# A change to a kernel

A Trainium2 kernel in raw Bass. Each change is traced through the code before it is run; then its result is given, and at the end why.

## The inputs

From the reference program:

~~~python
kernel_name = 'mk_macaron_d1_jaxref_r8_7b21a2'
_drawn_inputs = setup_inputs
def setup_inputs(seed: int=0):
    np.random.seed(seed)
    _w = jnp.asarray
    def _L0_attn_setup():
        import jax, jax.numpy as jnp
        import numpy as np
        HIDDEN = 256
        N_HEADS = 16
        N_KV_HEADS = 4
        HEAD_DIM = 128
        THETA = 10000.0
        MASK_NEG = -2.3819763e+38
        def apply_rotary_emb(x, theta=THETA):
            B, S, H, D = x.shape
            half = D // 2
            freqs = 1.0 / theta ** (jnp.arange(0, D, 2, dtype=jnp.float32) / D)
            ang = jnp.arange(S, dtype=jnp.float32)[:, None] * freqs[None, :]
            cos = jnp.cos(ang)[None, :, None, :]
            sin = jnp.sin(ang)[None, :, None, :]
            xf = x.astype(jnp.float32)
            x1, x2 = (xf[..., :half], xf[..., half:])
            real = x1 * cos - x2 * sin
            imag = x1 * sin + x2 * cos
            return jnp.concatenate([real, imag], axis=-1).astype(x.dtype)
        key = jax.random.key(seed)
        k1, k2, k3 = jax.random.split(key, 3)
        B, S = (2, 256)
        lim_qkv = 1.0 / np.sqrt(HIDDEN)
        lim_o = 1.0 / np.sqrt(N_HEADS * HEAD_DIM)
        x = jax.random.normal(k1, (B, S, HIDDEN), dtype=jnp.float32)
        Wqkv = jax.random.uniform(k2, (HIDDEN, (N_HEADS + 2 * N_KV_HEADS) * HEAD_DIM), minval=-lim_qkv, maxval=lim_qkv, dtype=jnp.float32)
        Wo = jax.random.uniform(k3, (N_HEADS * HEAD_DIM, HIDDEN), minval=-lim_o, maxval=lim_o, dtype=jnp.float32)
        return {'x': x, 'Wqkv': Wqkv, 'Wo': Wo}
    _L0_attn_in = _L0_attn_setup()
    def _L0_ffn_setup():
        import jax, jax.numpy as jnp
        import numpy as np
        B, T, D, F, E, K = (2, 128, 256, 96, 16, 2)
        key = jax.random.key(seed)
        k0, k1, k2, k3, k4 = jax.random.split(key, 5)
        scale = 0.02
        return {'x': jax.random.normal(k0, (B, T, D), dtype=jnp.float32), 'router_w': jax.random.normal(k1, (D, E), dtype=jnp.float32) * scale, 'gate_w': jax.random.normal(k2, (E, D, F), dtype=jnp.float32) * scale, 'up_w': jax.random.normal(k3, (E, D, F), dtype=jnp.float32) * scale, 'down_w': jax.random.normal(k4, (E, F, D), dtype=jnp.float32) * scale}
    _L0_ffn_in = _L0_ffn_setup()
    _d = {'L0_attn_x': _L0_attn_in['x'], 'L0_attn_Wqkv': _L0_attn_in['Wqkv'], 'L0_attn_Wo': _L0_attn_in['Wo'], 'L0_ffn_router_w': _L0_ffn_in['router_w'], 'L0_ffn_gate_w': _L0_ffn_in['gate_w'], 'L0_ffn_up_w': _L0_ffn_in['up_w'], 'L0_ffn_down_w': _L0_ffn_in['down_w']}
    _x0 = _d['L0_attn_x']
    _d['L0_attn_x'] = jax.random.normal(jax.random.fold_in(jax.random.key(seed), 1), (4, 512, 256), dtype=_x0.dtype)
    del _x0
    return _d
def setup_inputs(seed=0):
    import zlib
    import numpy as np
    out = dict(_drawn_inputs(seed))
    spreads = {}
    factors = {'L0_ffn_router_w': 8.0,
     'L0_ffn_gate_w': 7.789,
     'L0_ffn_up_w': 7.719,
     'L0_ffn_down_w': 7.69}
    for name, (base, spread) in spreads.items():
        noise = np.random.default_rng([zlib.crc32(name.encode()), seed]).standard_normal(out[name].shape)
        drawn = base * np.exp(spread * noise) if base else spread * noise
        out[name] = jnp.asarray(drawn.astype(out[name].dtype))
    for name, factor in factors.items():
        out[name] = (out[name] * factor).astype(out[name].dtype)
    return out
~~~

## The kernel

This version passes the check below. Parts that the changes do not touch are left out, as marked.

~~~python
from contextlib import ExitStack
import concourse.bass as bass
import numpy as np
from concourse import mybir
F32 = mybir.dt.float32
F32R = mybir.dt.float32r
BF16 = mybir.dt.bfloat16
I32 = mybir.dt.int32
ALU = mybir.AluOpType
ACT = mybir.ActivationFunctionType
AX_X = mybir.AxisListType.X
P = 128
EPS = 1e-5
TOP = 3.4028234e38
class Pool:
    def __init__(self, z, p, n, b0, b1, tiles, halves):
# ... lines 17 to 22 left out
        self.ns = z.E - 1 + -(-(2 * self.nt * P - (z.E - 1)) // P)
        self.end = tiles + self.ns
class Sizes:
    def __init__(self, x, wqkv, wo, router, gate):
        self.B, self.S, self.D = x
        self.E, _, self.F = gate
        self.T = self.S // P
        self.K = self.D // P
# ... lines 31 to 37 left out
        self.UA = self.UQ + self.UO
# ... lines 39 to 41 left out
def program(nc, A, z, ctx):
    B, S, D, E, F, T, K, G, KV, N = z.B, z.S, z.D, z.E, z.F, z.T, z.K, z.G, z.KV, z.N
    pools = []
    for n, b0, b1 in ((0, 0, 1), (0, 1, B), (1, 0, B - 1), (1, B - 1, B)):
        before = pools[-1] if pools else None
# ... lines 47 to 50 left out
    def sb(name, shape, dt, at=ctx):
        return at.enter_context(nc.sbuf_tensor("sb_" + name, shape, dt))
    def sem(name):
        return ctx.enter_context(nc.semaphore(name))
# ... lines 55 to 80 left out
    RW = D + 1
# ... lines 82 to 89 left out
    x = sb("x", [P, B, T, D], F32)
    xf = sb("xf", [P, K, S], F32)
    work = sb("work", [P, T * D], F32)
# ... lines 93 to 118 left out
    ps = ctx.enter_context(nc.psum_tensor("ps", [P, 8, 512], F32))
    xs = [nc.dram_tensor(f"xs{n}", (pools[n].pairs + P, RW), F32) for n in range(2)]
    xs += [xs[1], xs[0]]
    ys = [nc.dram_tensor(f"ys{q.p}", (q.ns * P, D), F32) for q in pools]
    RING, XR, FR, GR = 8, 10, 4, 16
    w_in = [sem(f"w_in{n}") for n in range(2)]
    raw_in = [sem(f"raw_in{u}") for u in range(z.UA)]
# ... lines 126 to 129 left out
    w_lo = sem("w_lo")
# ... lines 131 to 167 left out
    y_ps = sem("y_ps")
    y_evac = sem("y_evac")
# ... lines 170 to 198 left out
    SBANK, TBANK, OBANK, WBANK, JBANK = 0, 3, 5, 6, 7
# ... lines 200 to 202 left out
    def tiles_before(k, b=0):
        g, i = divmod(k, T)
# ... lines 205 to 254 left out
    def group_order(engine, g, table=None, first=False):
# ... lines 256 to 277 left out
    def task_count(k, col):
        more, k = divmod(k, UB)
        n = order.index((k, col))
# ... lines 281 to 299 left out
    def rope_slot(col):
        return FIRST.index(col) % 2
# ... lines 302 to 326 left out
    def qkv_w(g, col, k, part):
        at = (col % 2) * D + k * P
        return wA[:, 2 * (3 * g + col // 2) + part, at:at + P]
    def wo_w(g, h, part):
        hq = G * g + h
        at = (hq % 2) * D
        return wA[:, 2 * (z.UQ + hq // 2) + part, at:at + D]
    SCALE = -float(P) ** -0.5
    def mask_slots(n):
        at = (EVEN, ODD)[n] + 3
# ... lines 337 to 343 left out
        return m[:, :, (T - 1 - i) * P // 2:2 * P]
    HP = P // 2
    wF_flat = wF_raw[:].rearrange("p a c -> p (a c)")
    wA_flat = wA_raw[:].rearrange("p a c -> p (a c)")
    GU_AT, DN_AT = (0, 12 * 512), (12 * 512, EVEN * 512)
    def gu_w(n, at, width):
        return (wF_flat, wA_flat)[n][:, bass.ds(at + GU_AT[n], width)]
    def dn_w(n, at, width):
        return wF_flat[0:F, bass.ds(at + DN_AT[n], width)]
    def tile_at(q, s):
        r = s % XR
        if r >= 7:
            return work[:, (r - 7) * RW:(r - 6) * RW]
        flat, base = ((wF_flat, 20 * 512), (wA_flat, 27 * 512))[q.n]
        return flat[:, base + r * RW:base + (r + 1) * RW]
    def rows_of(q):
        if q.p == 2:
            return rowC[:]
        flat, at = (wF_flat, 24 * 512 + q.t0 * RW) if q.n == 0 else (wA_flat, 24 * 512)
        return flat[:, at:at + q.nt * RW].rearrange("p (j c) -> p j c", c=RW)
    def row(q, j):
        return rows_of(q)[:, j, 0:D]
    def a0_row(t):
        return xf[:].rearrange("p k s -> p (k s)")[:, t * D:(t + 1) * D]
    def zeros():
        return wA_flat[:, 24 * 512:24 * 512 + RW]
    ROUTE = [O, O, C, O]
    def plane(q, i):
        flat = ROUTE[q.p]["L"][:] if i == 0 else ROUTE[q.p]["lg"][:, i - 1]
        return flat[:, span(q)[0] * E:span(q)[1] * E].rearrange("p (t e) -> p t e", e=E)
    def per_token(q, name, i):
        return ROUTE[q.p][name][:, i, span(q)[0]:span(q)[1]]
    def span(q):
        return 0, q.nt
    def row_weights(q):
        return rows_of(q)[:, :, D:D + 1].rearrange("p j o -> p (j o)")
    def gap(q, i):
        return per_token(q, "lm", (5 if q.p == 0 else 3) + i)
    def onehot(q, i):
        return ROUTE[q.p]["mb"][:, i, 0:q.nt * E]
    def router_w(q, k):
        return ROUTE[q.p]["cf"][:, k * E:(k + 1) * E]
    def falling(q):
        return ROUTE[q.p]["cf"][:, K * E:(K + 1) * E]
    def slot_index(q):
        return ROUTE[q.p]["cf"][:, (K + 1) * E:(K + 1) * E + 1]
    def upper(q):
        return ROUTE[q.p]["cb"][:, 0:P]
    def ones(q):
        return ROUTE[q.p]["cb"][:, P:2 * P]
    def resets(q):
        at = 2 * P if q.nt == MT else 2 * P + MT * E
        return ROUTE[q.p]["cb"][:, at:at + q.nt * E]
    def lx(q, h):
        return lxC[:, 0] if q.p == 2 else wF_raw[:, 34 + (q.halves + h) % 2]
    XBANKS, GUBANKS, HBANK, YBANK, LXBANKS, A0BANKS = (0, 1), (3, 4), 2, 6, (7, 6), (JBANK, OBANK)
    LOGBANKS = (2, 5, None, 5)
    def rank_bank(q):
        return third_bank(RANKS) if q.p == 2 else LOGBANKS[q.p]
    def lx_bank(q, h):
        return LXBANKS[(q.halves + h) % 2] if q.n == 0 else third_bank(h) if q.p == 2 else JBANK
    def logits_at(q, h, halves=1):
        if q.p == 2:
            return ps[:, third_bank(h), 0:2 * E]
        bank = GUBANKS[1] if q.p == 1 else LOGBANKS[q.p]
        return ps[:, bank, 2 * h * E:2 * (h + halves) * E]
    def logits_of(q, h, t):
        bank = third_bank(h) if q.p == 2 else GUBANKS[1] if q.p == 1 else LOGBANKS[q.p]
        at = t * E if q.p == 2 else (2 * h + t) * E
        return ps[:, bank, at:at + P].rearrange("p (o e) -> p o e", e=E)
    def ranks_at(q):
        return ps[:, rank_bank(q), MT * E:MT * E + q.nt * E]
    def counts_at(q):
        return ps[:, rank_bank(q), 2 * MT * E:2 * MT * E + E]
    def copies(q, h):
        return (1, 2, 3 + h, 3 + pools[2].nh)[q.p]
    def x_at(s):
        return ps[:, XBANKS[s % 2], 0:K * P]
    def gu_ps(s):
        return ps[:, GUBANKS[s % 2]]
# ... lines 424 to 430 stand in the diff
    W_LANDED = 16 * (GU_PARTS + DN_PARTS)
    PROJECT_AT = [26, 28, 30, 32, 34, 35, 37]
    def projected_at(i):
        return PROJECT_AT.index(i) if i in PROJECT_AT else None
    BESIDE = {"pe": {-1: [("S", 0, 0), ("S", 0, 1)], 0: [("J", 0, 4)]}, "dve": {0: [("max", 0, 0), ("max", 0, 1)]}}
    def head_of(engine):
        ahead = [item for items in BESIDE.get(engine, {}).values() for item in items]
        return [item for item in group_order(engine, 0) if item[1] >= 0 and item not in ahead]
    def spread(items, extra, start=0.0, end=1.0):
        items = list(items)
        L = len(items)
        at = [int(L * (start + (end - start) * j / max(len(extra), 1))) for j in range(len(extra))]
        for j, (a, e) in enumerate(zip(at, extra)):
            items.insert(a + j, e)
        return items
    SPLIT_LATE = {"act": (0.3, 0.6), "dve": (0.5, 0.8)}
    GATHERS = {(0, 1): range(12, 16), (0, 3): range(16, 20), (0, 4): range(20, 24), (1, 2): range(24, 28),
               (1, 4): range(28, 32)}
    def turn_of(engine, b):
        out = []
        for g in range(1, KV + 1):
            items = group_order(engine, g, first=b == 0)
            if b == 0 and g == 2 and engine == "pool":
                items = spread(items, [("power", 0, 3)], 0.35, 0.4)
            elif b > 0 and g == 1 and engine == "pool":
                items = items + [("power", 0, (4, 6)[b - 1])]
            if g == 3 and b > 0 and engine == "pool":
                items = spread(items, [("power", 0, (5, 7)[b - 1])], 0.65, 0.7)
            if g == 3 and b > 0 and engine == "dve":
                items = spread(spread(items, [("early", b - 1, n) for n in range(4)], 0.05, 0.55),
                               [("early", b - 1, n) for n in (4, 5)], 0.85, 0.9)
            if (b, g) in GATHERS and engine == "pool":
                items = spread(items, [("gather", 0, j) for j in GATHERS[b, g]], 0.0, 0.5 if g == 1 else 1.0)
            if (b, g) == (0, 1) and engine in ("act", "dve"):
                items = spread(items, [("weights", 0, u) for u in range(LATE, z.UA)], *SPLIT_LATE[engine])
            if b == B - 2 and g == KV:
                items = third_pool(engine, g - KV, items)
                if engine == "pool":
                    items = spread(items, [("power", 0, 2 * B)], 0.8, 0.85)
            out += items
        return out
    SECOND = 3
    RESULTS_LEFT = 20
    LEAD, PACED = 9, 13
    EARLY_ROWS = 8
    SHARES = {
        "pe": {},
        "act": {0: [(0, 0.4, range(0, 8))], 1: [(0.13, 0.28, range(12, 16))]},
        "dve": {0: [(0.73, 0.74, range(0, 2)), (0.87, 0.89, range(2, 4)), (0.92, 0.98, range(4, 6))], 1: [(0.48, 0.86, range(12, 19))], 2: [(0.17, 0.51, range(20, 23))]},
        "pool": {2: [(0.29, 1, range(0, 8))], 3: [(0.02, 0.22, range(8, 15))]},
    }
    AFTER = {
        "pe": {0: {"S,1,3": 0, "W,-1,0": 1, "S,2,1": 2, "V,0,0": 3, "T,1,1": 4, "W,0,0": 5, "S,3,0": 6, "W,0,1": 7},
               1: {"T,-1,3": 8, "S,1,1": 9, "V,-1,3": 10, "S,1,3": 11},
               2: {"W,-3,1": 12}},
        "act": {0: {"exp,1,1": 8, "rope_hi,0,0": 9, "exp,2,2": 10, "rope_hi,0,1": 11},
               1: {"exp,0,3": 16, "a_hi,-1,0": 17},
               2: {"a_hi,-2,0": 18}},
        "dve": {0: {"max,2,2": 6, "recip,1,0": 7, "recip,2,0": 8, "x_add2,0,1": 9},
               1: {"pt_lo,-1,3": 10, "pt_lo,0,0": 11},
               2: {"a_lo,-2,0": 19}},
        "pool": {},
    }
    LOGIT_AFTER = [(0, 0, 0), (0, 1, 0), (0, 1, 1), (0, 2, 0), (1, -1, 3), (1, 0, 0), (2, -1, 1)]
    RANKS = len(LOGIT_AFTER) - 1
    def third_bank(h):
        g, i, j = LOGIT_AFTER[h]
        return TBANK + (tiles_before(g * T + i) + j + 1) % 2
    def third_tile(h):
        g, i, j = LOGIT_AFTER[h]
        return (B - 1) * PB + tiles_before(g * T + i) + j
    def third_pool(engine, g, items):
        due = [(int(len(items) * (start + (end - start) * j / len(steps))), n)
               for start, end, steps in SHARES[engine].get(g, []) for j, n in enumerate(steps)]
        out, after = [], AFTER[engine].get(g, {})
        for at, (what, k, n) in enumerate(items):
            out += [("third", 0, step) for place, step in due if place == at]
            out.append((what, k, n))
            step = after.get(f"{what},{k - (g or KV) * T},{n}")
            if step is not None:
                out.append(("third", 0, step))
        return out + [("third", 0, step) for place, step in due if place >= len(items)]
    def tail_of(engine):
        out = []
        for g in range(1, KV):
            items = [i for i in group_order(engine, g, ORDER_LAST if g == KV - 1 else None)
                     if not (i[0] in ("J", "Ja", "Jd") and i[2] < 0) and i[0] != "ln"]
            out += third_pool(engine, g, items)
        return out
    def steps(n):
        first, second = pools[2 * n:2 * n + 2]
        for i in range(-2, first.ns + second.ns + 2):
            q, at = (first, i) if i < first.ns else (second, i - first.ns)
            yield q, at, first.tiles + i
    def has_tile(n, at):
        return pools[2 * n].tiles <= at < pools[2 * n + 1].end
    def pool_of(at):
        return next(q for q in pools if at < q.end)
    def yo(s):
        at = 36 * 512 + (s % RING) * D
        return wA_flat[:, at:at + D]
    def loaded(s):
        return 16 * (s // XR + 1)
    def stored(s):
        return 16 * (s // RING + 1)
    def last_in(r, end):
        return max(s for s in range(end) if s % RING == r)
    LOAD_FROM, SPLIT_FROM, LATE = 1, 9, z.UA - 2
    def split_at(at):
        u, odd = divmod(at - SPLIT_FROM, 2)
        return u if odd == 0 and 0 <= u < LATE else None
    def load_at(at):
        u, odd = divmod(at - LOAD_FROM, 2)
        return u if odd == 0 and 0 <= u < LATE else None
    def pair(n, j):
        if n == 1:
            return divmod(j, 2)
        b, r = divmod(j, 2 * T)
        k, t = divmod(r, T)
        return b * T + t, k
    def gathers_of(q):
        return range(2 * q.t0, 2 * (q.t0 + q.nt))
    def accumulated(k):
        return 16 * (k + 1)
    ADD_FROM = 7
    def gathered(j):
        return wF_flat[:, (j % GR) * D:(j % GR + 1) * D]
    NORMS = [O["rs"][:, :, pools[p].t0:pools[p].t0 + pools[p].nt] for p in (0, 1)] + [rs[:]] * (2 * B - 2)
    NORMS += [C["rs"][:, :, 0:T], O["rs"][:, :, 0:T]]
    NORMS = list(enumerate(NORMS))
    chain = {"n": 0, "norms": 0}
    block = ctx.enter_context(nc.Block())
    def gate_up_weights(engine, n):
        width = E * z.GU // GU_PARTS
        for i in range(GU_PARTS):
            engine.dma_start((wF_flat, wA_flat)[n][:, GU_AT[n] + i * width:GU_AT[n] + (i + 1) * width],
                             A["wgu"][:, i * width:(i + 1) * width]).then_inc(w_in[n], 16)
    def down_weights(engine, n):
        width = E * D // DN_PARTS
        for i in range(DN_PARTS):
            engine.dma_start(wF_flat[0:F, DN_AT[n] + i * width:DN_AT[n] + (i + 1) * width],
                             A["wdn"][:, i * width:(i + 1) * width]).then_inc(w_in[n], 16)
    @block.sync
    def _(sp):
        def router_constants(q):
            sp.dma_start(ROUTE[q.p]["cf"][:], A["cf"]).then_inc(cf_in, 16)
        def rank_constants(q):
            sp.dma_start(ROUTE[q.p]["cb"][:], A["cb"]).then_inc(cb_in, 16)
        def zero_rows(n):
            end = pools[n].pairs
            sp.dma_start(xs[n][end:end + P, :], zeros()).then_inc(zero_out[n], 16)
        def load_tile(q, s):
            at = q.tiles + s
            if s == 0:
                sp.wait_ge(begin_done, q.p + 1)
            first = nc.values_load(begin[s:s + 1, q.p:q.p + 1], engines=[mybir.EngineType.SP], min_val=0, max_val=q.pairs,
                                   skip_runtime_bounds_check_because="the table holds the least of that and a place")
            if s == 0:
                sp.wait_ge(scattered[q.p], 16 * q.nt)
                if q.n == 0:
                    sp.wait_ge(zero_out[q.p], 16)
            if at >= XR:
                sp.wait_ge(y_evac, at - XR + 1)
            sp.dma_start(tile_at(q, at), xs[q.p][bass.ds(first, P), :]).then_inc(xg_in[at % XR], 16)
        def store_tile(q, s):
            at = q.tiles + s
            sp.wait_ge(y_evac, at + 1)
            sp.dma_start(ys[q.p][s * P:(s + 1) * P, :], yo(at)).then_inc(y_out[at % RING], 16)
        def mask(n):
            sp.dma_start(mask_slots(n), A["mask"]).then_inc(mask_in[n], 16)
        def tiles(first, second, then, at):
            loads = [(first, s) for s in range(first.ns)] + [(second, s) for s in range(second.ns)]
            out = 0
            for m, (q, s) in enumerate(loads):
                if m == at:
                    then()
                due = first.ns - RING if m == first.ns else m - XR + 1
                while out < due:
                    store_tile(*loads[out])
                    out += 1
                load_tile(q, s)
            while out < len(loads):
                store_tile(*loads[out])
                out += 1
        for b in range(B):
            sp.dma_start(x[:, b], A["x"][b]).then_inc(x_in[b], 16)
            if b == 0:
                sp.dma_start(ident[:], A["ident"]).then_inc(ident_in, 16)
                router_constants(pools[0])
                rank_constants(pools[0])
        sp.wait_ge(zero_set, 1)
        zero_rows(0)
        zero_rows(1)
        gate_up_weights(sp, 0)
        down_weights(sp, 0)
        tiles(pools[0], pools[1], lambda: mask(0), pools[0].ns + 1)
        mask(1)
        for r in range(RING):
            sp.wait_ge(y_out[r], stored(last_in(r, NFIRST)))
        for u in range(LATE, z.UA):
# ... lines 631 to 639 left out
        sp.wait_ge(wo_done, (G // 2) * ((B - 1) * UB + 2 * T))
        def last_constants():
            sp.wait_ge(pt_done, B * PB)
            router_constants(pools[3])
            rank_constants(pools[3])
        tiles(pools[2], pools[3], last_constants, XR)
        for b in range(B - 1):
            sp.wait_ge(gadd_done, 2 * T * (b + 1))
            sp.dma_start(A["out"][b], x[:, b]).then_inc(out_done, 16)
        for t in range(T):
            sp.wait_ge(gadd_done, 2 * T * (B - 1) + 2 * (t + 1))
            sp.dma_start(A["out"][B - 1][:, t], x[:, B - 1, t]).then_inc(out_done, 16)
        sp.wait_ge(out_done, 16 * (B - 1 + T))
    @block.scalar
    def _(act):
        def load_unit(u):
            if u == z.UQ:
                act.wait_ge(zero_out[0], 16)
                act.wait_ge(zero_out[1], 16)
            act.dma_start(unit(u)[2], A["wattn"][u]).then_inc(raw_in[u], 16)
        def weights(u):
            hi, rest, raw = unit(u)
            act.wait_ge(raw_in[u], 16)
            nc.scalar.activation(hi, raw, ACT.Copy).then_inc(w_hi, 1)
        def normalise(q, j):
            mv_q, rs_q = ROUTE[q.p]["mv"][:, 4], ROUTE[q.p]["rs"][:, 1]
            t = q.t0 + j
            if q.p < 2:
                act.wait_ge(ln_done, 1)
                at = t
            elif j < early.shape[2]:
                act.wait_ge(ln_done, 1 + j // T + 1)
                mv_q, rs_q, at = early[:, 0], early[:, 1], j
            else:
                act.wait_ge(ln_done, B)
                at = j - early.shape[2]
            if q.p == 2:
                act.wait_ge(proj_done, projected(0 if j < EARLY_ROWS else 1))
            nc.scalar.activation(row(q, j), x[:, t // T, t % T], ACT.Identity, bias=mv_q[:, at:at + 1],
                                 scale=rs_q[:, at:at + 1]).then_inc(xn_done[q.p], 1)
        def lx_copy(q, h):
            at = q.halves + h
            act.wait_ge(lt_done, at + 1)
            if at >= 2:
                act.wait_ge(logit_done, at if q.p == 2 else at - 1)
            nc.scalar.activation(lx(q, h), ps[:, lx_bank(q, h)], ACT.Copy).then_inc(lx_done, 1)
        def gap_tanh(q):
            act.wait_ge(gap_done, q.p + 1)
            nc.scalar.activation(gap(q, 1), gap(q, 0), ACT.Tanh, scale=-0.5).then_inc(gtanh_done, 1)
        def xt_copy(s):
            act.wait_ge(xt_ps, s + 1)
            nc.scalar.activation(xT[:, s % 2], x_at(s), ACT.Copy).then_inc(xt_done, 1)
        def silu(s):
            act.wait_ge(gu_done, s + 1)
            nc.scalar.activation(sg[:, s % 2], gu_ps(s)[:, 0:F], ACT.Silu).then_inc(silu_done, 1)
        def h_copy(s):
            act.wait_ge(ht_ps, s + 1)
            if s >= 2:
                act.wait_ge(y_ps, s - 1)
            nc.scalar.activation(hT[0:F, s % 2], h_at(s), ACT.Copy).then_inc(ht_done, 1)
        def first_head(i):
            if i in (24, 25):
                kk = i - 24
                act.wait_ge(a0T_done, 1)
                nc.scalar.activation(xh_at(kk), ps[:, A0BANKS[kk]], ACT.Copy).then_inc(ax_hi, 1)
            r = projected_at(i - 3)
            if r is not None and r <= G:
                rope_hi(0, -1, FIRST[r], counts=first_counts(r))
            r = projected_at(i - 1)
            if r is not None:
                task(0, -1, FIRST[r], counts=first_counts(r))
        def experts(n):
            for q, i, at in steps(n):
                if has_tile(n, at):
                    silu(at)
                if has_tile(n, at + 2) and (n == 0 or i + 2 >= AHEAD or q.p == 3):
                    xt_copy(at + 2)
                if has_tile(n, at - 1):
                    h_copy(at - 1)
                if n == 0 and split_at(at) is not None:
                    weights(split_at(at))
                if q.n == 0 and load_at(at) is not None:
                    load_unit(load_at(at))
                elif at == 0:
                    act.dma_start(cos[:], A["cos"]).then_inc(tab_in, 16)
                elif at == 2:
                    act.dma_start(sin[:], A["sin"]).then_inc(tab_in, 16)
                if q.p == 1:
                    first_head(i)
                    if i == q.ns - 1:
                        nc.scalar.activation(spare[:, 0:1], exponent[:, 0:1], ACT.Exp)
                elif q.p == 2 and i in (7, 8):
                    lx_copy(pools[3], i - 7)
                elif q.p == 2 and i == 17:
                    gap_tanh(pools[3])
        def ax_part(b, kk, n):
            act.wait_ge(proj_done, n + 1)
            nc.scalar.activation(xh_at(kk), ps[:, JBANK], ACT.Copy).then_inc(proj_act, 1)
        def task(b, k, col, counts=None):
            c = counts_of(b, k, col, counts)
            bank = bank_of_task(k, c)
            if col < 0:
                return ax_part(b, -1 - col, c[0])
            g = k // T + 1
            act.wait_ge(proj_done, c[0] + 1)
            if col == VCOL:
                act.wait_ge(rope_sum, c[1] - slot_left(col))
                nc.scalar.activation(ropeB[:, rope_slot(col)], ps[:, bank], ACT.Copy).then_inc(proj_act, 1)
                return
            if col == VALUES:
                if k >= 0:
                    act.wait_ge(pv_done, b * PB + max(tiles_before(g * T - T), 1))
                nc.scalar.activation(v_at(g, 0), ps[:, bank], ACT.Copy).then_inc(proj_act, 1)
                return
            r = c[1]
            if r >= 2:
                act.wait_ge(rope_sum, r - slot_left(col))
            act.wait_ge(proj_dve, c[2] + 1)
            scale = 1.0 if col == KCOL else SCALE
            slot = rope_slot(col)
            nc.scalar.activation(ropeB[0:HP, slot], ps[HP:P, bank], ACT.Copy, scale=scale)
            nc.scalar.activation(ropeB[HP:P, slot], ps[0:HP, bank], ACT.Copy, scale=scale).then_inc(proj_act, 1)
        def rope_hi(b, k, col, counts=None):
            c = counts_of(b, k, col, counts)
            g = k // T + 1
            act.wait_ge(rope_sum, c[1] + 1)
            if k >= 0:
                act.wait_ge(s_done, b * UB * G + max((g - 1) * T * G, 1))
            whole = xf[:, rope_slot(col)]
            first, dst, part = (first_k(g), k_at(g, 0), slice(0, S)) if col == KCOL else \
                               (first_q(g, col), q_at(g, col, 0), slice(P, S))
            nc.scalar.activation(first, whole[:, 0:P], ACT.Copy)
            nc.scalar.activation(dst[:, part], whole[:, part], ACT.Copy).then_inc(q_hi, 1)
        def exp(b, k, h):
            i = tile_of(b, k)
            m = b * UB * G + k * G + h
            act.wait_ge(nmax_done, m + 1)
            own = prob[k % 2][:, h, 0:(i + 1) * P]
            nc.scalar.activation(own, own, ACT.Exp, scale=-1.0, bias=nmax[:, k % 2, h:h + 1],
                                 accum_out=ssum[:, k % 2, h:h + 1]).then_inc(exp_done, 1)
        def pt_his(b, k, j):
            tb = tiles_before(k, b) + j
            n = b * PB + tb
            act.wait_ge(pt_done, n + 1)
            if not (b == 0 and tb < 4):
                act.wait_ge(pv_done, b * PB + max(tb - 3, 1))
            nc.scalar.activation(pT_at(tb, 0), ps[:, TBANK + tb % 2], ACT.Copy).then_inc(pt_hi, 1)
        def a_his(b, k):
            act.wait_ge(pv_done, b * PB + tiles_before(k + 1, b))
            if not (b == 0 and k < 2):
                act.wait_ge(wo_done, (G // 2) * (b * UB + k - 1))
            nc.scalar.activation(a_at(k, 0), ps[:, OBANK], ACT.Copy).then_inc(a_hi, 1)
        def do(b, items):
            for what, k, n in items:
                if what == "exp":
                    exp(b, k, n)
                elif what == "pt_hi":
                    pt_his(b, k, n)
                elif what == "a_hi":
                    a_his(b, k)
                elif what == "Ja":
                    task(b, k, n)
                elif what == "rope_hi":
                    rope_hi(b, k, n)
                elif what == "weights":
                    weights(n)
                elif what == "X":
                    xt_copy(pools[2].tiles + n)
                elif what == "silu":
# ... lines 809 to 839 left out
    def _(dve):
# ... lines 841 to 851 left out
        def mean_start(st, m):
# ... lines 853 to 856 left out
            step(nc.vector.scalar_tensor_tensor(m[:, 3], m2_e, EPS * D, m2_o, ALU.add, ALU.add))
# ... lines 858 to 860 left out
        def rsqrt_start(m, q):
            v, y = q[:, 0], q[:, 1]
            settle()
            nc.vector.scalar_tensor_tensor(q[:, 0], m[:, 3], 1.0 / D, m[:, 4], ALU.mult, ALU.add).then_inc(var_done, 1)
# ... lines 865 to 871 left out
        def normalise(b, t0, done):
            for t in (t0, t0 + 1):
                ins = nc.vector.tensor_scalar(work[:, t * D:(t + 1) * D], x[:, b, t], mv[:, 0, t:t + 1], rs[:, 1, t:t + 1],
# ... lines 875 to 990 left out
        def weights_low(u):
            hi, rest, raw = unit(u)
            dve.wait_ge(w_hi, u + 1)
            nc.vector.tensor_tensor(rest, raw, hi.bitcast(F32), ALU.subtract).then_inc(w_lo, 1)
# ... lines 995 to 997 left out
        def evacuate(q, s):
# ... lines 999 to 1001 left out
            nc.vector.tensor_scalar(yo(s), y_at(s), tile_at(q, s)[:, D:D + 1], None, ALU.mult).then_inc(y_evac, 1)
        def first_norm(i):
# ... lines 1004 to 1016 left out
            elif i == 25:
                for kk in range(K):
                    dve.wait_ge(ax_hi, kk + 1)
                    nc.vector.tensor_tensor(xl_at(kk), ps[:, A0BANKS[kk]], xh_at(kk).bitcast(F32), ALU.subtract)\
# ... lines 1021 to 1053 left out
        def experts(n):
            for q, i, at in steps(n):
# ... lines 1056 to 1070 left out
                if q.p == 1:
                    first_norm(i)
                    do(0, BESIDE["dve"].get(i - q.ns, []))
# ... lines 1074 to 1129 left out
        def task(b, k, col, counts=None):
# ... lines 1131 to 1133 left out
            if col < 0:
                dve.wait_ge(proj_act, c[0] + 1)
                nc.vector.tensor_tensor(xl_at(-1 - col), ps[:, bank], xh_at(-1 - col).bitcast(F32), ALU.subtract)\
                  .then_inc(proj_dve, 1)
                return
            if col == VALUES:
                dve.wait_ge(proj_act, c[0] + 1)
                nc.vector.tensor_tensor(v_at(g, 1), ps[:, bank], v_at(g, 0).bitcast(F32), ALU.subtract).then_inc(proj_dve, 1)
# ... lines 1142 to 1146 left out
            nc.vector.scalar_tensor_tensor(xf[:, rope_slot(col)], ps[:, bank], 1.0 if col == KCOL else SCALE, cos[:],
# ... lines 1148 to 1154 left out
        def maximum(b, k, h):
# ... lines 1156 to 1165 left out
            scores = ps[:, bank_of((k * G + h) % (UB * G)), 0:(i + 1) * P].rearrange("p (a c) -> p a c", a=parts)
# ... lines 1167 to 1169 left out
        def pt_los(b, k, j):
# ... lines 1171 to 1173 left out
            nc.vector.tensor_tensor(pT_at(tb, 1), ps[:, TBANK + tb % 2], pT_at(tb, 0).bitcast(F32), ALU.subtract).then_inc(pt_lo, 1)
# ... lines 1175 to 1179 left out
        def a_los(b, k):
            dve.wait_ge(a_hi, b * UB + k + 1)
            nc.vector.tensor_tensor(a_at(k, 1), ps[:, OBANK], a_at(k, 0).bitcast(F32), ALU.subtract).then_inc(a_lo, 1)
        def x_add(b, k, h):
# ... lines 1184 to 1188 left out
            at = (h % 2) * D
            i = tile_of(b, k_own)
            nc.vector.scalar_tensor_tensor(x[:, b, i], ps[:, wo_bank(b, k, h // 2), at:at + D], rinv[:, k % 4, h:h + 1],
# ... lines 1192 to 1266 left out
        for j in range(pools[3].ns + 2 - ADD_FROM, 2 * N):
            gather_add(j)
    @block.gpsimd
    def _(pool):
# ... lines 1271 to 1276 left out
        def scatter(q, n):
# ... lines 1278 to 1284 left out
            if q.p == 1 and 2 * n > LEAD:
                pool.wait_ge(y_evac, min(2 * n - LEAD, PACED))
            if q.p == 3 and n > 0:
                pool.wait_ge(y_evac, q.tiles - RESULTS_LEFT + n)
# ... lines 1289 to 1291 left out
            if n >= SECOND:
                t, was = n - SECOND, at - SECOND
                pool.wait_ge(first_in[was % FR], 16 * (was // FR + 1))
                nc.gpsimd.tensor_copy(rows_of(q)[:, t, D:D + 1], wgt[:, q.t0 + t:q.t0 + t + 1]).then_inc(second_set, 1)
# ... lines 1296 to 1298 left out
        def gather(n, j):
# ... lines 1300 to 1306 left out
            if n == 1:
                if q.p == 2:
                    pool.wait_ge(y_evac, pools[3].tiles + min(j + 1, pools[3].ns - 1))
# ... lines 1310 to 1355 left out
        for j in gathers_of(pools[0]):
            gather(0, j)
        power(*NORMS[2])
        pool.wait_ge(tab_in, 32)
        for r in range(G + 1):
            rope(0, -1, FIRST[r], counts=first_counts(r))
        do(0, spread(head_of("pool"), [("gather", 0, j) for j in range(2 * T, 3 * T)], 0.55, 1.0))
        for b in range(B - 1):
            do(b, turn_of("pool", b))
        do(B - 1, tail_of("pool"))
        power(*NORMS[2 * B + 1])
        for n in range(pools[3].nt + SECOND):
            scatter(pools[3], n)
        for q in pools[2:4]:
            for j in gathers_of(q):
                gather(1, j)
    @block.tensor
    def _(pe):
        def mm(out, lhsT, rhs, start, stop):
            return nc.tensor.matmul(out, lhsT, rhs, start=start, stop=stop)
        third = {"logits": 0, "ranks": 0}
        def logit_transposes(q, h):
            at = q.halves + h
            pe.wait_ge(xn_done[q.p], 2 * h + 2)
            if q.p == 2:
                pe.wait_ge(pt_lo, third_tile(h))
            elif q.p == 3:
                pe.wait_ge(lx_done, at)
            elif at >= 2:
                pe.wait_ge(lx_done, at - 1)
            for t in range(2):
                for k in range(K):
                    ins = nc.tensor.transpose(ps[:, lx_bank(q, h), (t * K + k) * P:(t * K + k + 1) * P],
                                              row(q, 2 * h + t)[:, k * P:(k + 1) * P], ident[:])
            ins.then_inc(lt_done, 1)
        def logits(q, h):
            at = q.halves + h
            if h == 0:
                pe.wait_ge(cf_in, 16 * (1 if q.p < 2 else q.p))
            pe.wait_ge(lx_done, at + 1)
            for t in range(2):
                for k in range(K):
                    columns = router_w(q, k).rearrange("p (o e) -> p o e", o=1).broadcast_to([P, P // E, E])
                    ins = mm(logits_of(q, h, t), lx(q, h)[:, (t * K + k) * P:(t * K + k + 1) * P], columns,
                             k == 0, k == K - 1)
            ins.then_inc(logit_done, 1)
            if q.p == 2:
                third["logits"] = copies(q, h)
        def ranks(q):
            pe.wait_ge(onehot_done, q.p + 1)
            if q.p > 0:
                pe.wait_ge(rank_read, q.p)
            if q.p == 2:
                pe.wait_ge(pt_lo, third_tile(RANKS))
                third["ranks"] = q.p + 1
            R = ranks_at(q)
            mm(R, upper(q), onehot(q, 0), True, False)
            by_tile = onehot(q, 1).rearrange("p (e t) -> p e t", e=E)
            mm(R.rearrange("p (e t) -> p e t", e=E)[:, :, 1:q.nt], ones(q), by_tile[:, :, 0:q.nt - 1], False, True)
            mm(counts_at(q), ones(q), by_tile[:, :, q.nt - 1], True, True).then_inc(rank_done, 1)
        def expert_of(q, s):
            return nc.values_load(tab[s:s + 1, q.p:q.p + 1], engines=[mybir.EngineType.PE], min_val=0, max_val=E - 1,
                                  skip_runtime_bounds_check_because="the table holds the least of E - 1 and a count")
        def tile_transposes(q, s):
            pe.wait_ge(xg_in[s % XR], loaded(s))
            for k in range(K):
                ins = nc.tensor.transpose(x_at(s)[:, k * P:(k + 1) * P], tile_at(q, s)[:, k * P:(k + 1) * P], ident[:])
            ins.then_inc(xt_ps, 1)
        def gate_up(q, s, e):
            pe.wait_ge(xt_done, s + 1)
            if s == 1:
                pe.wait_ge(lcopy_done, copies(pools[1], 0))
            for k in range(K):
                ins = mm(gu_ps(s)[:, 0:2 * F], xT[:, s % 2, k * P:(k + 1) * P], gu_w(q.n, e * z.GU + k * 2 * F, 2 * F),
                         k == 0, k == K - 1)
            ins.then_inc(gu_done, 1)
        def h_transpose(s):
            pe.wait_ge(h_done, s + 1)
            nc.tensor.transpose(h_at(s), sg[:, s % 2], ident[:]).then_inc(ht_ps, 1)
        def down(q, s, e):
# ... lines 1436 to 1443 stand in the diff
                do(0, BESIDE["pe"][i - q.ns])
            elif q.p == 1 and i == 23:
                pe.wait_ge(axn_done, 2)
                for kk in range(K):
                    for t in range(T):
                        ins = nc.tensor.transpose(ps[:, A0BANKS[kk], t * P:(t + 1) * P],
                                                  a0_row(t)[:, kk * P:(kk + 1) * P], ident[:])
                ins.then_inc(a0T_done, 1)
            elif q.p == 1 and projected_at(i) is not None:
                r = projected_at(i)
                if r == 0:
                    pe.wait_ge(w_lo, LATE)
                    pe.wait_ge(ax_hi, K)
                    pe.wait_ge(ax_lo, K)
                task(0, -1, FIRST[r], counts=first_counts(r))
            elif q.p == 2 and i == 0:
                project(B - 1, UB - 1, 0)
                project(B - 1, UB - 1, 1)
            elif q.p == 2 and i in (6, 7):
                logit_transposes(pools[3], i - 6)
            elif q.p == 2 and i in (8, 9):
                logits(pools[3], i - 8)
            elif q.p == 2 and i == 17:
                ranks(pools[3])
        def experts(n):
            e = {}
            def load_expert(at):
                q = pool_of(at)
                if at == q.tiles:
                    pe.wait_ge(tab_done, q.p + 1)
                e[at] = expert_of(q, at - q.tiles)
            load_expert(pools[2 * n].tiles)
            for q, i, at in steps(n):
                if has_tile(n, at):
                    gate_up(q, at, e[at])
                if has_tile(n, at + 2) and (n == 0 or i + 2 >= AHEAD or q.p == 3):
                    tile_transposes(pool_of(at + 2), at + 2)
                if has_tile(n, at) and has_tile(n, at + 1):
                    load_expert(at + 1)
                if has_tile(n, at - 2):
                    down(q, at - 2, e[at - 2])
                if has_tile(n, at - 1):
                    h_transpose(at - 1)
                beside(q, i)
        def bank_free(k, c):
            if k >= 0:
                pe.wait_ge(proj_act, c[0])
                pe.wait_ge(proj_dve, c[2])
            elif 2 <= c[0]:
                pe.wait_ge(proj_act, c[0] - 1)
                pe.wait_ge(proj_dve, min(c[0] - 1, G + 1))
        def ax_transposes(b, kk, c):
            pe.wait_ge(axn_done, 2 * b + 2)
            pe.wait_ge(proj_act, c[0])
            pe.wait_ge(proj_dve, c[2])
            for t in range(T):
                ins = nc.tensor.transpose(ps[:, JBANK, t * P:(t + 1) * P], work[:, t * D + kk * P:t * D + (kk + 1) * P], ident[:])
            ins.then_inc(proj_done, 1)
        def task(b, k, col, counts=None):
            c = counts_of(b, k, col, counts)
            if col < 0:
                return ax_transposes(b + 1, -1 - col, c)
            bank_free(k, c)
            bank = bank_of_task(k, c)
            g = (k // T + 1) % KV
            if col == VALUES:
                pe.wait_ge(proj_act, c[0])
                for t in range(T):
                    ins = nc.tensor.transpose(ps[:, bank, t * P:(t + 1) * P], ropeB[:, rope_slot(VCOL), t * P:(t + 1) * P],
                                              ident[:])
            else:
                o = ps[:, bank]
                for kk in range(K):
                    mm(o, qkv_w(g, col, kk, 0), xh_at(kk), kk == 0, False)
                    mm(o, qkv_w(g, col, kk, 1), xh_at(kk), False, False)
                    ins = mm(o, qkv_w(g, col, kk, 0), xl_at(kk), False, kk == K - 1)
            ins.then_inc(proj_done, 1)
        def scores_of(b, k, h):
            g, u = divmod(k, T)
            i = tile_of(b, k)
            m = k * G + h
            if not (b == 0 and m < 3):
                pe.wait_ge(nmax_done, b * UB * G + m - bank_before(m) + 1)
            if u < 2:
                pe.wait_ge(q_hi if i == 0 else q_lo, (G + 1) * (KV * b + g) + 2 + h)
            o = ps[:, bank_of(m % (UB * G)), 0:(i + 1) * P]
            rows = slice(i * P, (i + 1) * P)
            if i == 0:
                ins = mm(o, first_q(g, h), first_k(g), True, True)
            else:
                mm(o, q_at(g, h, 0)[:, rows], k_at(g, 0)[:, 0:(i + 1) * P], True, False)
                mm(o, q_at(g, h, 0)[:, rows], k_at(g, 1)[:, 0:(i + 1) * P], False, False)
                ins = mm(o, q_at(g, h, 1)[:, rows], k_at(g, 0)[:, 0:(i + 1) * P], False, True)
            ins.then_inc(s_done, 1)
        def prob_transposes(b, k, j):
# ... lines 1539 to 1545 left out
            for h in range(G):
                if j == 0:
                    pe.wait_ge(exp_done, b * UB * G + k * G + h + 1)
                ins = nc.tensor.transpose(ps[:, TBANK + tb % 2, h * P:(h + 1) * P], prob[k % 2][:, h, j * P:(j + 1) * P],
                                          ident[:])
            ins.then_inc(pt_done, 1)
        def values_of(b, k, j):
            g, u = divmod(k, T)
# ... lines 1554 to 1562 left out
            o = ps[:, OBANK]
# ... lines 1564 to 1566 left out
        def project(b, k, half):
            g = (k // T) % KV
            pe.wait_ge(a_lo, b * UB + k + 1)
            if b == 0 and k == 0 and half == 0:
                pe.wait_ge(y_evac, NFIRST)
# ... lines 1572 to 1578 left out
            if b == 0 and k == 3 * T and half == 0:
                pe.wait_ge(w_lo, z.UA)
            for h in (2 * half, 2 * half + 1):
                o = ps[:, wo_bank(b, k, half), (h % 2) * D:(h % 2) * D + D]
# ... lines 1583 to 1629 left out
def layouts(L0_attn_x, L0_attn_Wqkv, L0_attn_Wo, L0_ffn_router_w, L0_ffn_gate_w, L0_ffn_up_w, L0_ffn_down_w):
# ... lines 1631 to 1635 left out
    B, S, D, T, K, H, KV, G, E, F, N = z.B, z.S, z.D, z.T, z.K, z.H, z.KV, z.G, z.E, z.F, z.N
# ... lines 1637 to 1640 left out
    won = wo.reshape(z.UO, 2, P, D).transpose(0, 2, 1, 3).reshape(z.UO, P, 512)
# ... lines 1642 to 1649 left out
    return z, {
        "x": np.ascontiguousarray(x.reshape(B, T, P, D).transpose(0, 2, 1, 3)),
        "wgu": np.ascontiguousarray(gu),
        "wdn": np.ascontiguousarray(dw.transpose(1, 0, 2).reshape(F, E * D)),
# ... lines 1654 to 1662 left out
def kernel(**inputs):
# ... lines 1664 to 1670 left out
    dram["out"] = nc.dram_tensor("out_y", (z.B, P, z.T, z.D), F32, kind="ExternalOutput").ap()
    build(nc, dram, z)
    y = run_bass_kernel_spmd(nc, [arrays], core_ids=[0]).results[0]["out_y"]
    return y.transpose(0, 2, 1, 3).reshape(z.B, z.S, z.D)
~~~

## The check

Each version is built for the chip and then run in the instruction-level simulator with its race detector on. The run must end, and the outputs must be finite and agree with the reference within bounds. A version can fail by a data race, a semaphore race, a deadlock, NaN or inf, wrong values, a read of memory that it has not written, or a refusal by the build. The simulator fills memory that was never written with NaN and refuses most reads of bytes that still belong to an earlier tile.

## Change 1, to the kernel above

~~~diff
--- before.py
+++ after.py
@@ -424,7 +424,7 @@
     def h_at(s):
         return ps[0:F, HBANK, 0:P]
     def y_at(s):
-        return ps[:, YBANK, 0:D]
+        return ps[:, YBANK, (s % 2) * D:(s % 2) * D + D]
     def unit(u):
         return wA[:, 2 * u], wA[:, 2 * u + 1], wA_raw[:, 2 * u + 1]
     GU_PARTS, DN_PARTS = 4, 2
@@ -1436,8 +1436,8 @@
             pe.wait_ge(ht_done, s + 1)
             if s == pools[2].tiles:
                 pe.wait_ge(xadd_done, G * UB * B - G // 2)
-            if s >= 1:
-                pe.wait_ge(y_evac, s)
+            if s >= 2:
+                pe.wait_ge(y_evac, s - 1)
             mm(y_at(s), hT[0:F, s % 2], dn_w(q.n, e * D, D), True, True).then_inc(y_ps, 1)
         def beside(q, i):
             if q.p == 1 and i - q.ns in BESIDE["pe"]:
~~~

### Trace

1. The diff, hunk by hunk.
- Hunk 1: `y_at(s)` moves from `ps[:, YBANK, 0:D]` to `ps[:, YBANK, (s % 2) * D:(s % 2) * D + D]`. It touches PSUM bank `YBANK` = 6, the matmul in `down` and the read in `evacuate`.
- Hunk 2: the wait in `down` goes from `y_evac >= s` (s >= 1) to `y_evac >= s - 1` (s >= 2). It touches `y_evac`, on the TensorE queue.

2. Shapes. The input x is (4, 512, 256), so D = 256. Even s takes fp32 columns 0:256 (bytes 0 to 1023 of each partition's bank), odd s takes 256:512 (bytes 1024 to 2047). `ps` is `[P, 8, 512]`, so both halves are in bounds, both start 4-byte aligned, and both lie in bank 6. Each spans all 128 partitions, hence all four quadrants. An output of 256 columns fits one bank. The operands are legal.

3. Writer and reader. TensorE writes: `mm(y_at(s), hT[0:F, s % 2], dn_w(q.n, e * D, D), True, True).then_inc(y_ps, 1)`. VectorE reads: `nc.vector.tensor_scalar(yo(s), y_at(s), tile_at(q, s)[:, D:D + 1], None, ALU.mult).then_inc(y_evac, 1)`. The waits at the head of `evacuate` (lines 999 to 1001) are left out. Both use `y_at(s)` with the global tile index (`down(q, at - 2, ...)`; `yo(s)` indexes by the same s), so evacuation s reads the half that `down` s wrote. `y_evac` = n means evacuations 0 to n-1 are complete.

4. Byte-level reuse. s = 0: no wait, left half. s = 1: no wait now, right half. s = 2: waits `y_evac >= 1`, evacuation 0 done, left half free. s = 10: `y_evac >= 9`, evacuations 0 to 8 done, and 8 was the last reader of the left half. Last tile s = end-1: evacuation end-3 done, same parity. No half is overwritten before its own reader has finished.

5. Written-bits. Every `down` has start = True and stop = True. The start flag clears bits over the whole bank but leaves data, and nothing accumulates across tiles, so the other half keeps its values for VectorE. That suspicion closes on `True, True`.

6. Bank-level question: can `down(s)` write bank 6 while evacuation s-1 reads bank 6? The old wait `y_evac >= s` held it back. The new wait covers only s-2. The Trainium skill, page "PSUM — Partial Sum Buffer", states that two engines on one bank and quadrant collide even on disjoint columns, and that guards go by bank, not by address. So another path has to order evacuation s-1 before `down(s)`.

7. Other waits before `down(s)`. It waits `ht_done >= s + 1`, from `h_copy(s)`, which waits `ht_ps >= s + 1` and `y_ps >= s - 1`; neither names `y_evac`. In TensorE order, with at = s + 2, step at issues `gate_up(s+2)`, `tile_transposes(s+4)`, `down(s)`, `h_transpose(s+1)`. The previous step issued `down(s-1)` and then `h_transpose(s)`, which waits `h_done >= s + 1`. The producer of `h_done` is not printed. `tile_transposes(s+4)` waits on a load that waited `y_evac >= (s+4) - XR + 1` = s - 5, far short of s. `gate_up` waits `xt_done`, a ScalarE count that follows TensorE alone.

8. Could VectorE order close it through `h_done`? That needs the instruction giving `h_done` = s + 1 to run after evacuation s-1 completes, if it sits on VectorE at all. The h product of tile s needs only `silu(s)`, issued at step s, while evacuation s-1 needs `down(s-1)`, issued at step s + 1, directly ahead of `h_transpose(s)`. The order inside the VectorE `experts` (lines 1056 to 1070) is left out. No printed line puts evacuation s-1 ahead of that increment, so the printed lines give no such edge.

9. First trips with numbers. `down(0)` at step at = 2 writes columns 0:256 and raises `y_ps` to 1, which frees evacuation 0 to read bank 6. `down(1)` at step at = 3 has s = 1, so `if s >= 2` skips the wait; it needs `ht_done >= 2` only. `h_copy(1)` has no `y_ps` wait for s < 2. The write to columns 256:512 and the VectorE read of 0:256 share bank 6 on all quadrants with nothing between them. The same pair recurs at s = 10 (evacuation 9) and at the last tile.

10. Other users of bank 6. `WBANK` = 6, `LXBANKS` = (7, 6). `project` waits `y_evac >= NFIRST` before its first write, unchanged. `down` at `pools[2].tiles` waits `xadd_done >= G * UB * B - G // 2`, which leaves two additions out; `wo_bank` is not printed, so their bank cannot be read off. These come later than step 9 or involve only `down(0)`, whose columns are unchanged.

11. Semaphores. The change weakens one wait and adds none, so no cycle arises; `y_evac` still has the single incrementing instruction quoted in step 3.

12. Weighing. Bytes, bounds and written-bits hold. What remains is the TensorE write of tile s against the VectorE read of tile s-1 in bank 6, unordered by any printed line at s = 1 and repeated at later tiles. The race detector should report it as a PSUM bank conflict at `down(1)` against evacuation 0. A pass would need an edge through `h_done` in the omitted VectorE order. The change is an attempt at double buffering, not a probe.

Verdict before the run: it fails with a data race (chance of passing: 12 in 100).

### Result

The version failed with a data race.

~~~text
PsumBankConflict: PSUM bank conflict (core 0): PE WRITE(ps) and the earlier DVE READ(ps) both use PSUM bank 6, partitions 0-31, and nothing orders them: the earlier instruction is DVE instruction #116 and engine PE is only synchronized with DVE instructions through #114.
Prior Instruction I-4734 : DVE TensorScalarPtr wait:S[y_ps]>=1 out=[dt.float32@sb_wA_raw_set+18432:[[20480, 128], [1, 256]]] in=[dt.float32@ps_set+3072:[[4096, 128], [1, 256]], dt.float32@sb_wF_raw_set+10496:[[20480, 128], [1, 1]]] op0=AluOpType.mult reverse0=False op1=AluOpType.bypass reverse1=False apply_transpose=False is_tensor_scalar_addr=False is_scalar_tensor_tensor=False is_tensor_tensor_scan=False negate_second_output=False  update:S[y_evac]++1
Current Instruction I-10259 :  PE Matmult out=[dt.float32@ps_set+3328:[[4096, 128], [1, 256]]] in=[dt.float32@sb_wF_raw_set:R[PE_tmp_10257][[20480, 96], [1, 256]], dt.float32@sb_hT_set+128:[[256, 96], [1, 128]]] start_tensor_calc=True stop_tensor_calc=True tile_size=(128, 128) tile_position=(0, 0)  update:S[y_ps]++1
~~~

## Why change 1 failed

Another version passed the same check. Against the failing version:

~~~diff
--- before.py
+++ after.py
@@ -424,7 +424,7 @@
     def h_at(s):
         return ps[0:F, HBANK, 0:P]
     def y_at(s):
-        return ps[:, YBANK, (s % 2) * D:(s % 2) * D + D]
+        return ps[:, YBANK, 0:D]
     def unit(u):
         return wA[:, 2 * u], wA[:, 2 * u + 1], wA_raw[:, 2 * u + 1]
     GU_PARTS, DN_PARTS = 4, 2
@@ -535,13 +535,13 @@
         return 16 * (s // RING + 1)
     def last_in(r, end):
         return max(s for s in range(end) if s % RING == r)
-    LOAD_FROM, SPLIT_FROM, LATE = 1, 9, z.UA - 2
+    LATE = z.UA - 2
+    LOAD_AT = [5, 9, 13, 17, *range(21, 49, 2)]
+    SPLIT_AT = [13, 17, 21, 25, *range(27, 55, 2)]
     def split_at(at):
-        u, odd = divmod(at - SPLIT_FROM, 2)
-        return u if odd == 0 and 0 <= u < LATE else None
+        return SPLIT_AT.index(at) if at in SPLIT_AT else None
     def load_at(at):
-        u, odd = divmod(at - LOAD_FROM, 2)
-        return u if odd == 0 and 0 <= u < LATE else None
+        return LOAD_AT.index(at) if at in LOAD_AT else None
     def pair(n, j):
         if n == 1:
             return divmod(j, 2)
@@ -720,9 +720,9 @@
                     weights(split_at(at))
                 if q.n == 0 and load_at(at) is not None:
                     load_unit(load_at(at))
-                elif at == 0:
+                elif at == 22:
                     act.dma_start(cos[:], A["cos"]).then_inc(tab_in, 16)
-                elif at == 2:
+                elif at == 24:
                     act.dma_start(sin[:], A["sin"]).then_inc(tab_in, 16)
                 if q.p == 1:
                     first_head(i)
@@ -1436,11 +1436,13 @@
             pe.wait_ge(ht_done, s + 1)
             if s == pools[2].tiles:
                 pe.wait_ge(xadd_done, G * UB * B - G // 2)
-            if s >= 2:
-                pe.wait_ge(y_evac, s - 1)
+            if s >= 1:
+                pe.wait_ge(y_evac, s)
             mm(y_at(s), hT[0:F, s % 2], dn_w(q.n, e * D, D), True, True).then_inc(y_ps, 1)
         def beside(q, i):
             if q.p == 1 and i - q.ns in BESIDE["pe"]:
+                if i == q.ns:
+                    pe.wait_ge(w_lo, LATE)
                 do(0, BESIDE["pe"][i - q.ns])
             elif q.p == 1 and i == 23:
                 pe.wait_ge(axn_done, 2)
@@ -1452,7 +1454,7 @@
             elif q.p == 1 and projected_at(i) is not None:
                 r = projected_at(i)
                 if r == 0:
-                    pe.wait_ge(w_lo, LATE)
+                    pe.wait_ge(w_lo, 3)
                     pe.wait_ge(ax_hi, K)
                     pe.wait_ge(ax_lo, K)
                 task(0, -1, FIRST[r], counts=first_counts(r))
~~~

`y_at(s)` alternates between two halves of one bank, and `down` now waits only `if s >= 2: pe.wait_ge(y_evac, s - 1)`.

The offsets name the pair. I-4734 reads `ps_set+3072` = 6 × 512, columns 0:256, after `y_ps>=1`: evacuation 0. I-10259 writes `ps_set+3328` = 3072 + 256 from `sb_hT_set+128`, slot 1: `down(1)`. For s = 1 no `y_evac` wait is issued. PE is synchronized with DVE only through #114, and the read is #116.

The deciding rule is in the Trainium skill, "PSUM — Partial Sum Buffer": two engines on one bank and quadrant collide even on disjoint columns, so the guard goes by bank. The message agrees.

In the original kernel `pe.wait_ge(y_evac, s)` protected the same matmul and read. The passing version restores `if s >= 1: pe.wait_ge(y_evac, s)`, so evacuation s-1 completes before `down(s)` writes. That is a cure, not a silencing. It also returns `y_at` to `0:D`, which is safe only with that wait; the wait with the halves kept is not run. Its other hunks move the attention-weight loads and splits, the `cos` and `sin` loads and the `w_lo` waits; none names `y_at` or `y_evac`, and the original kernel passes without them.

A chip would be harmed whenever the two overlap in time: that page reports `PSUM_COLLISION`, status 1004, and mostly wrong data for the colliding reader.

The trace in hindsight. Step 6 decided it, and step 9 named the exact pair, `down(1)` against evacuation 0.

Step 7 is false in "a ScalarE count that follows TensorE alone": `first_head` puts `task` on that queue, and `task` holds `act.wait_ge(proj_dve, c[2] + 1)`, a VectorE count. It belongs to `q.p == 1` and left the reported pair unordered.

Step 8 rested on the left-out producer of `h_done`; the message settles it: order reaches #114, likely that producer, short of #116. Step 10 rested on the unprinted `wo_bank`, step 11's single incrementer on printed lines only. The recurrence at later tiles, steps 9 and 12, is not run.

To carry over. When a change double-buffers a matmul output in PSUM and loosens the wait on its reader, compute the bank of each slot: two slots in one bank and quadrant still need the previous read complete before the next TensorE write. Run the first trip whose wait the new condition skips.
